# A change to a kernel

A Trainium2 kernel in raw Bass. Each change is traced through the code before it is run; then its result is given, and at the end why.

## The inputs

From the reference program:

~~~python
kernel_name = 'mk_adaln_d2_jaxref_r8_f3b2fb'
~~~

The reference program's inputs, by name, type and shape:

~~~text
L0_attn_x: float32 [2, 1024, 128]
L0_attn_WQ: float32 [128, 128]
L0_attn_WK: float32 [128, 128]
L0_attn_WV: float32 [128, 128]
L0_attn_WO: float32 [128, 128]
L0_ffn_gate_w: float32 [64, 128]
L0_ffn_gate_bias: float32 [64]
L0_ffn_eg_w: float32 [64, 64, 128]
L0_ffn_eu_w: float32 [64, 64, 128]
L0_ffn_ed_w: float32 [64, 128, 64]
L0_ffn_sg_w: float32 [128, 128]
L0_ffn_su_w: float32 [128, 128]
L0_ffn_sd_w: float32 [128, 128]
L0_c: float32 [2, 128]
L0_wmod: float32 [128, 768]
L1_attn_ln0_w: float32 [128]
L1_attn_ln0_b: float32 [128]
L1_attn_ln1_w: float32 [4, 128]
L1_attn_ln1_b: float32 [4, 128]
L1_attn_ln2_w: float32 [4, 128]
L1_attn_ln2_b: float32 [4, 128]
L1_attn_time_decay: float32 [4, 128]
L1_attn_time_first: float32 [4, 128]
L1_attn_tmk: float32 [4, 128]
L1_attn_tmv: float32 [4, 128]
L1_attn_tmr: float32 [4, 128]
L1_attn_Wk: float32 [4, 128, 128]
L1_attn_Wv: float32 [4, 128, 128]
L1_attn_Wr: float32 [4, 128, 128]
L1_attn_Wo: float32 [4, 128, 128]
L1_attn_cmk: float32 [4, 128]
L1_attn_cmr: float32 [4, 128]
L1_attn_Wck: float32 [4, 512, 128]
L1_attn_Wcv: float32 [4, 128, 512]
L1_attn_Wcr: float32 [4, 128, 128]
L1_ffn_gate_w: float32 [128, 8]
L1_ffn_w1: float32 [8, 128, 64]
L1_ffn_w2: float32 [8, 64, 128]
L1_ffn_w3: float32 [8, 128, 64]
L1_c: float32 [2, 128]
L1_wmod: float32 [128, 768]
~~~

## The kernel

This version passes the check below. Parts that the changes do not touch are left out, as marked.

~~~python
import math
from contextlib import ExitStack
import concourse.bass as bass
from concourse import mybir
ALU = mybir.AluOpType
ACT = mybir.ActivationFunctionType
F32 = mybir.dt.float32
BF16 = mybir.dt.bfloat16
AX_X = mybir.AxisListType.X
P = 128
B = 2
S = 1024
T = B * S
NT = T // P
CH = 512
NC = T // CH
H = 16
DK = P // H
HG = 4
NG = B * H // HG
NEG = -1e30
ROWS = 9 * DK
RING = 4
EXP_LN_SET = 6
VECS = ["ln1_w", "ln1_b", "ln2_w", "ln2_b", "time_decay", "time_first", "tmk", "tmv", "tmr", "cmk", "cmr"]
LN1W, LN1B, LN2W, LN2B, DECAY, FIRST, TMK, TMV, TMR, CMK, CMR = range(11)
LAYERS = 4
class Memory:
    def __init__(self, nc, ctx):
        self.nc, self.ctx = nc, ctx
    def sb(self, name, shape, dt=F32):
        return self.ctx.enter_context(self.nc.sbuf_tensor(name, shape, dt))
    def sem(self, name):
        return self.nc.alloc_semaphore(name)
class LnSems:
    def __init__(self, mem):
        self.centred = mem.sem("ln_centred")
        self.squared = mem.sem("ln_squared")
        self.variance = mem.sem("ln_variance")
        self.logged = mem.sem("ln_logged")
        self.rstd = mem.sem("ln_rstd")
        self.scaled = mem.sem("ln_scaled")
def chunk(c, n=CH):
    return slice(c * n, (c + 1) * n)
def load_act_set(nc, act, set_id):
    act.add_instruction(mybir.InstLoadActFuncSet(name=nc.get_next_instruction_name(), act_func_set_id=set_id,
                                                 engine=mybir.EngineType.Activation, ins=[], outs=[]))
def ln_centre(pe, G, n, src, par=None):
    par = n % 2 if par is None else par
    if not isinstance(n, int) or n >= 2:
        pe.wait_ge(G.ln.scaled, n - 1)
    pe.matmul(G.bank[par][:, :], G.centre[:, :], src, start=True, stop=True).then_inc(G.ln.centred, 1)
def ln_variance(pe, G, n, par=None):
    par = n % 2 if par is None else par
    pe.wait_ge(G.ln.squared, n + 1)
    if not isinstance(n, int) or n >= 2:
        pe.wait_ge(G.ln.rstd, n - 1)
    pe.matmul(G.bank[2 + par][:, :], G.mean[:, :], G.sq[:, par, :], start=True, stop=True)\
        .then_inc(G.ln.variance, 1)
def ln_square(act, G, n, par=None):
    par = n % 2 if par is None else par
    act.wait_ge(G.ln.centred, n + 1)
    if not isinstance(n, int) or n >= 2:
        act.wait_ge(G.ln.variance, n - 1)
    act.activation(G.sq[:, par, :], G.bank[par][:, :], ACT.Square).then_inc(G.ln.squared, 1)
def ln_rstd(act, G, n, par=None):
    par = n % 2 if par is None else par
    act.wait_ge(G.ln.variance, n + 1)
    if not isinstance(n, int) or n >= 2:
        act.wait_ge(G.ln.scaled, n - 1)
    act.activation(G.rs[:, par, :], G.bank[2 + par][:, :], ACT.Ln, bias=G.eps[:, 0:1])\
        .then_inc(G.ln.logged, 1)
    act.wait_ge(G.ln.logged, n + 1)
    act.activation(G.rs[:, par, :], G.rs[:, par, :], ACT.Exp, scale=-0.5).then_inc(G.ln.rstd, 1)
def ln_scale(dve, G, n, dst, w, par=None):
    par = n % 2 if par is None else par
    dve.wait_ge(G.ln.rstd, n + 1)
    dve.scalar_tensor_tensor(dst, G.bank[par][:, :], w, G.rs[:, par, :], ALU.mult, ALU.mult)\
        .then_inc(G.ln.scaled, 1)
class Global:
    pass
def stage_setup(nc, G, A):
    mem = G.mem
    with ExitStack() as ctx:
# ... lines 85 to 104 left out
        with nc.Block() as block:
            @block.sync
            def _(sp):
                for c in range(NC):
                    sp.dma_start(x_tok[:, 4 * c:4 * c + 4, :], x_d[:, 4 * c:4 * c + 4, :]).then_inc(x_in[c], 16)
                for i, name in enumerate(["WQ", "WK", "WV", "WO"]):
                    sp.dma_start(w_nat[:, i, :], A["L0_attn_" + name]).then_inc(w_in, 16)
                sp.dma_start(gate_nat[:, :], A["L0_ffn_gate_w"]).then_inc(w_in, 16)
                sp.dma_start(G.gate1[:, :], A["L1_ffn_gate_w"]).then_inc(vec_in, 16)
                sp.dma_start(G.gate_bias[:, :], A["L0_ffn_gate_bias"].rearrange("(o e) -> o e", o=1)
                             .to_broadcast([P, 64])).then_inc(vec_in, 16)
            @block.scalar
            def _(act):
                for i in range(2):
                    with nc.allow_non_contiguous_dma(reason="two columns of 128"):
                        act.dma_start(c_t[:, i, :], A[f"L{i}_c"].rearrange("b p -> p b")).then_inc(c_in, 16)
                    act.dma_start(wmod[:, i, :, :], A[f"L{i}_wmod"].rearrange("k (j m) -> k j m", j=6))\
                        .then_inc(c_in, 16)
                for v, name in enumerate(VECS):
                    act.dma_start(vec_rows[4 * v:4 * v + 4, :], A["L1_attn_" + name]).then_inc(vec_in, 16)
                for v, name in enumerate(["ln0_w", "ln0_b"]):
                    act.dma_start(vec_rows[44 + v:45 + v, :], A["L1_attn_" + name].rearrange("(o c) -> o c", o=1))\
                        .then_inc(vec_in, 16)
# ... lines 128 to 160 left out
            def _(dve):
# ... lines 162 to 194 left out
                for l in range(2):
                    dve.scalar_tensor_tensor(mag[:, l], gates[:, l], -1.0, gates[:, l], ALU.mult, ALU.max)\
                        .then_inc(mod_step, 1)
                dve.tensor_scalar(ones, ones, 1.0, None, ALU.add).then_inc(mod_step, 1)
                dve.wait_ge(mod_step, 5)
                dve.tensor_scalar(mag[:, :, :, :], mag[:, :, :, :], 0.25, None, ALU.max).then_inc(mod_step, 1)
                dve.wait_ge(mod_step, 6)
                for l in range(2):
# ... lines 203 to 270 left out
                def keep(c):
                    for i in range(2):
                        act.wait_ge(qk_psum, 2 * c + i + 1)
                        if c >= 2:
                            act.wait_ge(parts_out[i][c % 2], (16, 48)[i])
                        act.copy(part[:, i, 0, c % 2, :], G.bank[4 + i][:, :]).then_inc(hi_done, 1)
                    act.wait_ge(v_psum, c + 1)
                    for g in range(4):
                        mm = act.copy(G.va[:, 4 * (c // 2) + g, 4 * (c % 2):4 * (c % 2) + 4, :, 0:DK],
                                      G.bank[6][:, :].rearrange("p (t g h d) -> p g t h d", t=4, g=4, h=4)[:, g])
                    mm.then_inc(v_kept, 1)
# ... lines 282 to 306 left out
                        dve.tensor_tensor(part[:, i, 2, c % 2, :], rest[:, i, c % 2, :], part[:, i, 1, c % 2, :],
                                          ALU.subtract).then_inc(lo_done, 1)
                for c in range(NC):
                    b = c // 2
                    ln_scale(dve, G, c, h[:, chunk(c)], ca[:, b:b + 1])
                    dve.wait_ge(G.ln.scaled, c + 1)
                    dve.tensor_scalar(h[:, chunk(c)], h[:, chunk(c)], sa[:, b:b + 1], None, ALU.add)\
                        .then_inc(h_done, 1)
                    if c >= 1:
                        split(c - 1)
                split(NC - 1)
            @block.sync
            def _(sp):
                def store(c):
                    sp.wait_ge(lo_done, 2 * c + 1)
                    sp.dma_start(G.rows_d[0].rearrange("(a d) h t -> (d h) a t", a=3)[:, :, chunk(c)],
                                 part[:, 0, :, c % 2, :]).then_inc(parts_out[0][c % 2], 16)
                    sp.wait_ge(lo_done, 2 * c + 2)
                    for a in range(3):
                        sp.dma_start(G.rows_d[1].rearrange("(r a d) h t -> a (d h) r t", r=3, a=3)[a][:, :, chunk(c)],
                                     part[:, 1, :, c % 2, :]).then_inc(parts_out[1][c % 2], 16)
                store(0)
                store(1)
                for par in range(2):
                    sp.wait_ge(parts_out[0][par], 16)
                    sp.wait_ge(parts_out[1][par], 48)
                sp.wait_ge(G.ones_done, 1)
                load_group(sp, G, 0)
                store(2)
                store(3)
def load_group(sp, G, g):
    heads, tokens = bass.ds(HG * (g % 4), HG), bass.ds((g // 4) * S, S)
    for r in range(3):
        sp.dma_start(G.qa[3 * DK * r:3 * DK * (r + 1), g % RING, :, :], G.rows_d[0][:, heads, tokens])\
            .then_inc(G.qk_in, 16)
    sp.dma_start(G.ka[0:ROWS, g % RING, :, :], G.rows_d[1][:, heads, tokens]).then_inc(G.qk_in, 16)
def stage_attention(nc, G):
    mem = G.mem
    SCALE = 1.0 / math.sqrt(DK)
    PIECES = [(h, i, k0, min(CH, (i + 1) * P - k0), i if k0 == 0 else 4 + i)
              for h in range(HG) for i in range(8) for k0 in range(0, (i + 1) * P, CH)]
    NP = len(PIECES)
    UNITS = [(c, j, p) for c in range(2) for j in range(4 * c + 4) for p in range(2)]
    NU = len(UNITS)
    NQ = NU // 2
    LEAD = 0.84
    reduce_cost = [nk + CH // 4 for _, _, _, nk, _ in PIECES]
    widths = [CH * (c + 1) - max(CH * c, P * j) for c, j, _ in UNITS]
    total_cost, pieces_cost = sum(4 * n for n in widths), sum(reduce_cost)
    SCHED, at, passed, reduced = [], 0, 0, 0
    for u, n in enumerate(widths):
        slots = []
        for cost in (2 * CH, 2 * n, 2 * n if u % 2 else 2 * n):
            passed += cost if slots or u == 0 else 0
            first = at
            while at < NP and reduced < pieces_cost * passed / (LEAD * total_cost):
                reduced += reduce_cost[at]
                at += 1
            slots.append(range(first, at))
        SCHED.append(slots)
    assert at == NP
    TURN = next(u for u in range(NU) if SCHED[u][0].stop == NP) + 2
    PV_C0 = 9
    DEN_C0, OUT_C0 = PV_C0 + 2, PV_C0 + 5
    TAIL_DEN = 2
    with ExitStack() as ctx:
        m = Memory(nc, ctx)
        qa, ka, qk_in = G.qa, G.ka, G.qk_in
        va_g = [m.sb(f"va_g{i}", [P, 8, HG, 32]) for i in range(2)]
        pt = m.sb("pt", [P, 4, 2, CH])
        part_max = m.sb("part_max", [P, HG, 12])
        top = m.sb("top", [P, HG, 8])
        neg = m.sb("neg", [P, 3, HG, 8], BF16)
        neg_rest = m.sb("neg_rest", [P, 2, HG, 8])
        neg_t = m.sb("neg_t", [3 * HG * 8, P], BF16)
        acc = m.sb("acc", [P, 2, CH])
        rden = m.sb("rden", [P, 2, CH])
        v_in = mem.sem("v_in")
        piece_psum, piece_max = mem.sem("piece_psum"), mem.sem("piece_max")
        max_step = mem.sem("max_step")
        neg_turned, neg_kept = mem.sem("neg_turned"), mem.sem("neg_kept")
        neg_in = mem.sem("neg_in")
        score_psum, prob_done, pv_done = mem.sem("score_psum"), mem.sem("prob_done"), mem.sem("pv_done")
        acc_kept, den_psum = mem.sem("acc_kept"), mem.sem("den_psum")
        den_log, den_inv, out_done = mem.sem("den_log"), mem.sem("den_inv"), mem.sem("out_done")
        score_bank = [G.pair[0], G.pair[1]]
        max_bank = [G.bank[4], G.bank[5]]
        acc_bank, misc = G.bank[6], G.bank[7]
        def groups(eng, body):
            body(0, 0, first=True)
            body(1, 1)
            with eng.Fori(1, NG // 2 - 1) as pair:
                for k in range(2):
                    body(2 * pair + k, k)
            body(NG - 2, 0)
            body(NG - 1, 1, last=True)
        with nc.Block() as block:
            @block.sync
            def _(sp):
                def neg_rows(g):
                    sp.wait_ge(neg_kept, g + 1)
                    for a in range(3):
                        sp.dma_start(qa[ROWS + a:ROWS + a + 1, g % RING, :, :].rearrange("o h (t c) -> o (h t) c", c=P),
                                     neg_t[32 * a:32 * a + 32, :]).then_inc(neg_in, 16)
                for g in (1, 2):
                    sp.wait_ge(qk_in, 64 * g)
                    load_group(sp, G, g)
# ... lines 414 to 420 left out
                with sp.Fori(1, NG - 3) as g:
                    scored = NU * g
                    sp.compute_val(scored)
                    sp.wait_ge(qk_in, 64 * (g + 3))
# ... lines 425 to 430 left out
            def _(pool):
                for g in range(2):
                    pool.tensor_copy(va_g[g][:, :, :, :], G.va[:, g, :, :, :]).then_inc(v_in, 1)
                with pool.Fori(1, NG // 2) as pair:
                    for k in range(2):
                        g = 2 * pair + k
                        pool.wait_ge(pv_done, NQ * (g - 1))
                        pool.tensor_copy(va_g[k][:, :, :, :],
                                         G.va[:, bass.ds(g, 1), :, :, :].rearrange("p o t h r -> p (o t) h r"))\
                            .then_inc(v_in, 1)
            @block.tensor
            def _(pe):
                def pieces(g, which):
                    for n in which:
                        h, i, k0, nk, _ = PIECES[n]
                        if not isinstance(g, int) or NP * g + n >= 2:
                            pe.wait_ge(piece_max, NP * g + n - 1)
                        if n == 0:
                            pe.wait_ge(qk_in, 64 * (g + 1))
                        diagonal = k0 + nk == (i + 1) * P
                        bank = max_bank[n % 2]
                        mm = pe.matmul(bank[:, 0:nk], qa[0:ROWS, g % RING, h, chunk(i, P)],
                                       ka[0:ROWS, g % RING, h, k0:k0 + nk], start=True, stop=True)
                        if diagonal:
                            mm = pe.matmul(bank[:, nk - P:nk], G.identb[:, :], G.mask_qk[:, :], start=False, stop=True,
                                           skip_group_check=True)
                        mm.then_inc(piece_psum, 1)
                def scores(g, u):
                    c, j, p = UNITS[u]
                    q0 = max(CH * c, P * j)
                    n = CH * (c + 1) - q0
                    if u == 0:
                        pe.wait_ge(neg_in, 48 * (g + 1))
                    if u >= 2:
                        pe.wait_ge(prob_done, NU * g + u - 1)
                    for k in range(2):
                        out = score_bank[u % 2][:, k, :]
                        diagonal = j >= 4 * c
                        mm = pe.matmul(out[:, 0:n], ka[0:ROWS + 3, g % RING, 2 * p + k, chunk(j, P)],
                                       qa[0:ROWS + 3, g % RING, 2 * p + k, q0:q0 + n], start=True, stop=True)
                        if diagonal:
                            mm = pe.matmul(out[:, 0:P], G.identb[:, :], G.mask_kq[:, :], start=False, stop=True,
                                           skip_group_check=True)
                    mm.then_inc(score_psum, 1)
                def outputs(g, k, q):
                    c, j, _ = UNITS[2 * q]
                    q0 = max(CH * c, P * j)
                    n = CH * (c + 1) - q0
                    pe.wait_ge(prob_done, NU * g + 2 * q + 2)
                    if q == 0:
                        pe.wait_ge(v_in, g + 1)
                    if j == 0 and (not isinstance(g, int) or 2 * g + c):
                        pe.wait_ge(acc_kept, 2 * g + c)
                    for h in range(HG):
                        mm = pe.matmul(acc_bank[32 * h:32 * h + 32, q0 - CH * c:CH], va_g[k][:, j, h, :],
                                       pt[:, 2 * (q % 2) + h // 2, h % 2, 0:n], start=(j == 0),
                                       stop=(j >= 4 * c), skip_group_check=True)
                    mm.then_inc(pv_done, 1)
                def denominators(g, c):
                    pe.wait_ge(acc_kept, 2 * g + c + 1)
                    if not isinstance(g, int) or 2 * g + c:
                        pe.wait_ge(den_log, 2 * g + c)
                    pe.matmul(misc[:, :], G.den_row[:, :], acc[:, c, :], start=True, stop=True).then_inc(den_psum, 1)
                def turn_neg(g):
                    pe.wait_ge(max_step, 6 * (g + 1))
                    pe.transpose(misc[:, :].bitcast(BF16)[0:3 * HG * 8, 0:P], neg[:, :, :, :].rearrange("p a h t -> p (a h t)"),
                                 G.identb[:, :]).then_inc(neg_turned, 1)
                def group(g, k, first=False, last=False):
                    for u in range(NU):
                        if not last:
                            pieces(g + 1, SCHED[u][0])
                            if u == TURN:
                                pe.wait_ge(den_log, 2 * g + 1)
                                turn_neg(g + 1)
                        scores(g, u)
                        if not last:
                            pieces(g + 1, SCHED[u][1])
                        if u % 2 and u >= 3:
                            outputs(g, k, (u - 3) // 2)
                        if not last:
                            pieces(g + 1, SCHED[u][2])
                        if u == DEN_C0:
                            denominators(g, 0)
                        if u == TAIL_DEN and not first:
                            pe.wait_ge(neg_kept, g + 1)
                            denominators(g - 1, 1)
                    outputs(g, k, NQ - 1)
                pieces(0, range(NP))
                turn_neg(0)
                pe.wait_ge(neg_kept, 1)
                groups(pe, group)
                denominators(NG - 1, 1)
            @block.scalar
            def _(act):
                def probabilities(g, u):
                    c, j, p = UNITS[u]
                    n = CH * (c + 1) - max(CH * c, P * j)
                    act.wait_ge(score_psum, NU * g + u + 1)
                    if not isinstance(g, int) or g or u >= 4:
                        act.wait_ge(pv_done, NQ * g + max(0, u // 2 - 1))
                    act.activation(pt[:, u % 4, :, 0:n], score_bank[u % 2][:, :, 0:n], ACT.Exp, scale=SCALE)\
                        .then_inc(prob_done, 1)
                def inverse(g, c):
                    act.wait_ge(den_psum, 2 * g + c + 1)
                    if not isinstance(g, int) or g:
                        act.wait_ge(out_done, 2 * g)
                    act.activation(rden[:, c, :], misc[:, :], ACT.Ln).then_inc(den_log, 1)
                    act.wait_ge(den_log, 2 * g + c + 1)
                    act.activation(rden[:, c, :], rden[:, c, :], ACT.Exp, scale=-1.0).then_inc(den_inv, 1)
                def group(g, k, first=False, last=False):
                    for u in range(NU):
                        probabilities(g, u)
                        if u == DEN_C0 + 1:
                            inverse(g, 0)
                        if u == TAIL_DEN + 1 and not first:
                            inverse(g - 1, 1)
                groups(act, group)
                inverse(NG - 1, 1)
            @block.vector
            def _(dve):
                def pieces(g, which):
                    for n in which:
                        h, i, k0, nk, slot = PIECES[n]
                        dve.wait_ge(piece_psum, NP * g + n + 1)
                        dve.tensor_reduce(part_max[:, h, slot:slot + 1], max_bank[n % 2][:, 0:nk], AX_X, ALU.max)\
                            .then_inc(piece_max, 1)
                def negate(g):
                    dve.wait_ge(piece_max, NP * (g + 1))
                    dve.tensor_tensor(part_max[:, :, 4:8], part_max[:, :, 4:8], part_max[:, :, 8:12], ALU.max)\
                        .then_inc(max_step, 1)
                    dve.wait_ge(max_step, 6 * g + 1)
# ... lines 562 to 572 left out
                def keep_neg(g):
                    dve.wait_ge(neg_turned, g + 1)
                    if not isinstance(g, int) or g:
                        dve.wait_ge(neg_in, 48 * g)
                    dve.tensor_copy(neg_t[:, :], misc[:, :].bitcast(BF16)[0:3 * HG * 8, 0:P]).then_inc(neg_kept, 1)
                def keep_acc(g, c):
                    dve.wait_ge(pv_done, NQ * g + (4, NQ)[c])
                    dve.tensor_copy(acc[:, c, :], acc_bank[:, :]).then_inc(acc_kept, 1)
                def normalise(g, c):
                    dve.wait_ge(den_inv, 2 * g + c + 1)
                    dve.tensor_tensor(G.o[:, g % 4, bass.ds((g // 4) * S + c * CH, CH)], acc[:, c, :], rden[:, c, :],
                                      ALU.mult).then_inc(out_done, 1)
                def group(g, k, first=False, last=False):
                    for u in range(NU):
                        if not last:
                            for which in SCHED[u]:
                                pieces(g + 1, which)
                            if u == TURN:
                                negate(g + 1)
                                keep_neg(g + 1)
                        if u == PV_C0 + 1:
                            keep_acc(g, 0)
                        if u == OUT_C0:
                            normalise(g, 0)
                        if u == 0 and not first:
                            keep_acc(g - 1, 1)
                        if u == TAIL_DEN + 2 and not first:
                            normalise(g - 1, 1)
                pieces(0, range(NP))
                negate(0)
                keep_neg(0)
# ... lines 604 to 606 left out
BIG = 3e38
def stage_router(nc, G):
    mem = G.mem
    E, GROUPS, KEEP_GROUPS, TOP = 64, 8, 4, 6
    PER = E // GROUPS
    with ExitStack() as ctx:
# ... lines 613 to 635 left out
        with nc.Block() as block:
            @block.tensor
            def _(pe):
                def project(c):
                    if c >= 1:
                        pe.wait_ge(x_new, c)
                    for g in range(4):
                        mm = pe.matmul(G.bank[4][:, :], G.wo_t[:, g, :], G.o[:, g, chunk(c)], start=(g == 0), stop=(g == 3))
                    mm.then_inc(wo_psum, 1)
                def logits(c):
                    pe.wait_ge(h_done, c + 1)
                    if c >= 1:
                        pe.wait_ge(exp_done, c)
                    for t in range(4):
                        mm = pe.matmul(G.bank[5][:, chunk(t, E)], G.h[:, chunk(4 * c + t, P)], G.gate0[:, :],
                                       start=True, stop=True)
                    mm.then_inc(logit_psum, 1)
                def turn(c):
                    pe.wait_ge(comb_done, c + 1)
                    if c >= 1:
                        pe.wait_ge(comb_split, 5 * c)
                    for t in range(4):
                        mm = pe.transpose(G.bank[6][0:E, chunk(t, P)], chosen[:, 4 * c + t, :], G.ident[:, :])
                    mm.then_inc(comb_psum, 1)
# ... lines 660 to 671 left out
            def _(act):
                for c in range(NC):
                    ln_square(act, G, n0 + c)
                    ln_rstd(act, G, n0 + c)
                    act.wait_ge(logit_psum, c + 1)
                    act.activation(score[:, 4 * c:4 * c + 4, :],
                                   G.bank[5][:, 0:4 * E].rearrange("p (t e) -> p t e", t=4), ACT.Exp, scale=-1.0)\
                        .then_inc(exp_done, 1)
            @block.vector
            def _(dve):
                count = [0]
                def link(ins):
                    count[0] += 1
                    ins.then_inc(step, 1)
                    dve.wait_ge(step, count[0])
                def residual(c):
                    dve.wait_ge(wo_psum, c + 1)
                    dve.scalar_tensor_tensor(G.x[:, chunk(c)], G.bank[4][:, :], ga[:, c // 2:c // 2 + 1],
                                             G.x[:, chunk(c)], ALU.mult, ALU.add).then_inc(x_new, 1)
                def route(c):
# ... lines 692 to 696 left out
                    link(dve.tensor_tensor(sc, sc, G.gate_bias[:, :].unsqueeze(1).to_broadcast([P, 4, E]), ALU.add))
                    link(dve.tensor_reduce(gmax[:, t4, 0:GROUPS], sc.rearrange("p t (g e) -> p t g e", g=GROUPS), AX_X, ALU.max))
                    for t in range(4 * c, 4 * c + 4):
                        last = dve.max(best[:, t, :], gmax[:, t, 0:GROUPS])
                    link(last)
                    link(dve.tensor_copy(pick[:, t4, 0:KEEP_GROUPS], best[:, t4, 0:KEEP_GROUPS]))
# ... lines 703 to 711 left out
                    for t in range(4 * c, 4 * c + 4):
                        last = dve.max(best6[:, t, :], wide[:, t, 0:E])
                    link(last)
                    link(dve.tensor_copy(pick6[:, t4, 0:TOP], best6[:, t4, 0:TOP]))
# ... lines 716 to 756 left out
            def _(sp):
                for c in range(NC):
                    sp.wait_ge(comb_split, 5 * c + 5)
                    sp.dma_start(G.comb_d[:, :, chunk(c)], part[:, c % 2, :, :]).then_inc(comb_out[c % 2], 16)
                for k in range(2):
                    sp.wait_ge(comb_out[k], 16 * NC // 2)
def stage_experts(nc, G, A):
    mem = G.mem
    STEPS = 33
    with ExitStack() as ctx:
# ... lines 767 to 782 left out
        def steps(eng, body):
            body(0, 0)
            with eng.Fori(0, (STEPS - 3) // 2) as i:
                body(2 * i + 1, 1)
                body(2 * i + 2, 0)
            body(STEPS - 2, 1)
            body(STEPS - 1, 0, last=True)
        def before(s, c):
            return not isinstance(s, int) or 4 * s + c >= 1
        with nc.Block() as block:
            @block.sync
            def _(sp):
                def weights(s, k):
                    e = 2 * (s - 1)
                    for j, name in enumerate(("eg_w", "eu_w")):
                        sp.dma_start(raw[k][:, j, :], A["L0_ffn_" + name].rearrange("e i h -> (e i) h")
                                     [bass.ds(64 * e, P), :]).then_inc(raw_in[k], 16)
                    sp.dma_start(raw[k][:, 2, :].rearrange("h (e i) -> h e i", e=2),
                                 A["L0_ffn_ed_w"][bass.ds(e, 2), :, :].rearrange("e h i -> h e i")).then_inc(raw_in[k], 16)
                def factors(s, k):
                    sp.dma_start(comb6[k][:, :], G.comb_d.rearrange("e a n -> (e a) n")[bass.ds(6 * (s - 1), 6), :])\
                        .then_inc(comb_in[k], 16)
                for j, name in enumerate(("sg_w", "su_w", "sd_w")):
                    sp.dma_start(raw[0][:, j, :], A["L0_ffn_" + name]).then_inc(raw_in[0], 16)
                weights(1, 1)
# ... lines 808 to 819 left out
            def _(pool):
                pool.memset(sel6[:, :], 1.0).then_inc(sel_done, 1)
                pool.memset(one[:, :], 1.0).then_inc(sel_done, 1)
                pool.wait_ge(sel_done, 2)
                pool.affine_select(out=sel6[:, 0:64], in_=sel6[:, 0:64], compare_op=ALU.is_ge, fill=0.0, base=2,
                                   pattern=[[0, 64]], channel_multiplier=-1).then_inc(sel_done, 1)
                pool.affine_select(out=sel6[:, 64:P], in_=sel6[:, 64:P], compare_op=ALU.is_ge, fill=0.0, base=-3,
                                   pattern=[[0, 64]], channel_multiplier=1).then_inc(sel_done, 1)
            @block.tensor
            def _(pe):
                def turn(s, k):
                    pe.wait_ge(raw_in[k], 48 * (s // 2 + 1))
                    pe.wait_ge(w_kept, s)
                    for j in range(3):
                        mm = pe.transpose(t_bank[:, chunk(j, P)], raw[k][:, j, :], G.ident[:, :])
                    mm.then_inc(w_turned, 1)
                def down(s, c, k, first, last):
                    pe.wait_ge(hid_done, 4 * s + c + 1)
                    pe.matmul(y_bank[c][:, :], wt[k][:, 2, :], hid[:, c, :], start=first, stop=last,
                              skip_group_check=True).then_inc(y_psum, 1)
                def step(s, k, last=False):
                    for c in range(NC):
# ... lines 842 to 845 left out
                        pe.matmul(g_bank[:, :], wt[k][:, 0, :], G.h[:, chunk(c)], start=True, stop=True).then_inc(g_psum, 1)
                        if c == 1 and not last:
                            turn(s + 1, 1 - k)
                        if c >= 2:
                            down(s, c - 2, k, isinstance(s, int) and s == 0, last)
                        elif not isinstance(s, int) or s >= 1:
                            down(s - 1, c + 2, 1 - k, isinstance(s, int) and s == 1, False)
                        if before(s, c):
                            pe.wait_ge(gu_done, 4 * s + c)
                        pe.matmul(u_bank[:, :], wt[k][:, 1, :], G.h[:, chunk(c)], start=True, stop=True).then_inc(u_psum, 1)
                        if before(s, c):
                            pe.wait_ge(hid_done, 4 * s + c)
                        if isinstance(s, int) and s == 0:
                            pe.matmul(c_bank[:, :], one[:, 0:P], one[:, :], start=True, stop=True).then_inc(c_psum, 1)
                        else:
                            if c == 0:
                                pe.wait_ge(comb_in[k], 16 * ((s + 1) // 2))
# ... lines 863 to 876 left out
            def _(act):
                def keep_weights(s, k):
                    act.wait_ge(w_turned, s + 1)
                    if not isinstance(s, int) or s >= 2:
                        act.wait_ge(y_psum, 4 * (s - 1))
                    act.copy(wt[k][:, :, :], t_bank[:, 0:3 * P].rearrange("p (j m) -> p j m", j=3)).then_inc(w_kept, 1)
                def step(s, k, last=False):
                    for c in range(NC):
                        act.wait_ge(g_psum, 4 * s + c + 1)
                        if not isinstance(s, int) or 4 * s + c >= 2:
                            act.wait_ge(gu_done, 4 * s + c - 1)
                        act.activation(sg[:, c % 2, :], g_bank[:, :], ACT.Silu).then_inc(silu_done, 1)
                        if c == 1 and not last:
                            keep_weights(s + 1, 1 - k)
                keep_weights(0, 0)
# ... lines 892 to 894 left out
            def _(dve):
                def step(s, k, last=False):
                    for c in range(NC):
                        n = 4 * s + c
                        dve.wait_ge(silu_done, n + 1)
                        dve.wait_ge(u_psum, n + 1)
                        dve.tensor_tensor(gu[:, c % 2, :], sg[:, c % 2, :], u_bank[:, :], ALU.mult).then_inc(gu_done, 1)
                        dve.wait_ge(gu_done, n + 1)
                        dve.wait_ge(c_psum, n + 1)
                        if not isinstance(s, int) or n >= 4:
                            dve.wait_ge(y_psum, n - 3)
                        dve.tensor_tensor(hid[:, c, :], gu[:, c % 2, :], c_bank[:, :], ALU.mult).then_inc(hid_done, 1)
# ... lines 907 to 911 left out
def stage_rwkv_in(nc, G):
    mem = G.mem
    with ExitStack() as ctx:
# ... lines 915 to 921 left out
        CALLS = [(0, 0), (0, 1), (0, 2), (1, 0), (0, 3), (1, 1), (1, 2), (1, 3)]
        with nc.Block() as block:
            @block.tensor
            def _(pe):
                for n, (which, c) in enumerate(CALLS):
                    if which == 1:
                        pe.wait_ge(h_done, c + 1)
                    ln_centre(pe, G, n0 + n, (h if which else G.x)[:, chunk(c)])
                    if n >= 1:
                        ln_variance(pe, G, n0 + n - 1)
                ln_variance(pe, G, n0 + 7)
            @block.scalar
            def _(act):
                for n in range(len(CALLS)):
                    ln_square(act, G, n0 + n)
                    if n >= 1:
                        ln_rstd(act, G, n0 + n - 1)
                ln_rstd(act, G, n0 + 7)
            @block.vector
            def _(dve):
                for n, (which, c) in enumerate(CALLS):
                    bb = c // 2
                    if which == 0:
                        ln_scale(dve, G, n0 + n, h[:, chunk(c)], ca[:, bb:bb + 1])
                        dve.wait_ge(G.ln.scaled, n0 + n + 1)
                        dve.tensor_scalar(h[:, chunk(c)], h[:, chunk(c)], sa[:, bb:bb + 1], None, ALU.add).then_inc(h_done, 1)
                    else:
                        ln_scale(dve, G, n0 + n, G.r[:, chunk(c)], w)
                        dve.wait_ge(G.ln.scaled, n0 + n + 1)
                        dve.tensor_scalar(G.r[:, chunk(c)], G.r[:, chunk(c)], b, None, ALU.add).then_inc(G.r_done, 1)
def stage_rwkv(nc, G, A):
    mem = G.mem
    WK, WV, WR, WO, WCR, WCK, WCV = 0, 1, 2, 3, 4, 5, 9
    NB = 13
    STEPS = 13
    with ExitStack() as ctx:
# ... lines 958 to 986 left out
        def seq(b, q):
            return slice(b * S + q * CH, b * S + (q + 1) * CH)
        with nc.Block() as block:
            @block.sync
            def _(sp):
                with sp.Fori(0, LAYERS) as l:
                    sp.wait_ge(w_turned, 4 * l)
                    one = bass.ds(l, 1)
                    for i, name in enumerate(("Wk", "Wv", "Wr", "Wo", "Wcr")):
                        sp.dma_start(raw[:, i, :], A["L1_attn_" + name][one].rearrange("o a c -> (o a) c"))\
                            .then_inc(w_in, 16)
                    sp.dma_start(raw[:, WCK:WCK + 4, :],
                                 A["L1_attn_Wck"][one].rearrange("o (j f) c -> f (o j) c", f=P)).then_inc(w_in, 16)
                    sp.dma_start(raw[:, WCV:WCV + 4, :].rearrange("p j f -> p (j f)"),
                                 A["L1_attn_Wcv"][one].rearrange("o c f -> (o c) f")).then_inc(w_in, 16)
            @block.tensor
            def _(pe):
                def turn(l):
                    pe.wait_ge(w_in, 112 * (l + 1))
                    pe.wait_ge(relu_done, 16 * l)
                    pe.wait_ge(r_new, 4 * l)
                    for i in range(NB):
                        mm = pe.transpose(G.bank[4 + i // 4][:, chunk(i % 4, P)], raw[:, i, :], G.ident[:, :])
                        if i % 4 == 3 or i == NB - 1:
                            mm.then_inc(w_turned, 1)
                def time_mix(l, b):
# ... lines 1013 to 1019 left out
                    for q in range(2):
                        ch = 4 * l + 2 * b + q
                        pe.wait_ge(mix1, ch + 1)
                        if b == 0 and q == 0:
                            pe.wait_ge(w_kept, 4 * (l + 1))
                        pe.wait_ge(k_kept, ch)
# ... lines 1026 to 1031 left out
                def output(l, b):
                    for q in range(2):
                        pe.wait_ge(wd, STEPS * (2 * l + b + 1))
                        if b == 0:
                            pe.wait_ge((k_kept, v_kept)[q], 4 * l + 4)
                        else:
                            pe.wait_ge(relu_done, 8 * (2 * l + 1))
                        pe.matmul(G.bank[4 + q][:, :], wt[:, WO, :], rw[:, chunk(q)], start=True, stop=True)\
# ... lines 1040 to 1048 left out
                def channel_mix(l, b):
                    u = 2 * l + b
                    def up(q, j):
                        if 4 * q + j >= 2:
                            pe.wait_ge(relu_done, 8 * u + 4 * q + j - 1)
                        pe.matmul(G.bank[4 + j % 2][:, :], wt[:, WCK + j, :], mix[:, 0, q, :], start=True, stop=True)\
                            .then_inc(f_psum, 1)
                    def down(q, j):
                        pe.wait_ge(kf_done, 8 * u + 4 * q + j + 1)
                        if j == 0:
                            if b == 0:
                                pe.wait_ge(sr_done, 2 * l + 2)
                            else:
                                pe.wait_ge(r_new, 4 * l + 2)
                        mm = pe.matmul(G.bank[6 + q][:, :], wt[:, WCV + j, :], kf[:, j, q, :], start=(j == 0), stop=(j == 3))
                        if j == 3:
                            mm.then_inc(kv_psum, 1)
# ... lines 1066 to 1104 left out
                def decays(u):
                    act.wait_ge(wd, STEPS * u + 2)
                    act.activation(e1b[:, :], e1b[:, :], ACT.Exp).then_inc(wa, 1)
                    act.wait_ge(wp, 3 * u + 1)
                    act.activation(e2b[:, :], e2b[:, :], ACT.Exp).then_inc(wa, 1)
                def weights(u):
                    act.wait_ge(wd, STEPS * u + 4)
                    act.activation(e1[:, :], e1[:, :], ACT.Exp).then_inc(wa, 1)
                    act.wait_ge(wd, STEPS * u + 5)
                    act.activation(e2[:, :], e2[:, :], ACT.Exp).then_inc(wa, 1)
                def inverse(u):
                    act.wait_ge(wd, STEPS * u + 11)
                    act.activation(e1[:, :], e1[:, :], ACT.Ln).then_inc(wa, 1)
                    act.wait_ge(wa, 6 * u + 5)
                    act.activation(e1[:, :], e1[:, :], ACT.Exp, scale=-1.0).then_inc(wa, 1)
                def relus(u, q):
                    for j in range(4):
                        f = 8 * u + 4 * q + j
                        act.wait_ge(f_psum, f + 1)
                        if 4 * q + j >= 2:
                            act.wait_ge(kf_done, f - 1)
                        else:
                            act.wait_ge(kf_done, 8 * u)
                        act.activation(rl[:, j % 2, :], G.bank[4 + j % 2][:, :], ACT.Relu).then_inc(relu_done, 1)
                def gate(u):
                    act.wait_ge(cr_psum, u + 1)
                    act.activation(sc[:, :, :], pair[:, 2:4, :], ACT.Sigmoid).then_inc(sc_done, 1)
                    load_act_set(nc, act, EXP_LN_SET)
                def norm2(l, b):
                    n = n0 + 8 * l + 4 + 2 * b
                    for q in range(2):
                        ln_square(act, G, n + q, q)
                    for q in range(2):
                        ln_rstd(act, G, n + q, q)
# ... lines 1139 to 1161 left out
                def recurrence(l, b):
                    u = 2 * l + b
                    pool.wait_ge(wd, STEPS * u + 1)
                    pool.tensor_tensor(e2b[:, :], k_s[:, b, :], pp[:, 1:S + 1], ALU.subtract).then_inc(wp, 1)
                    pool.wait_ge(wa, 6 * u + 4)
                    pool.tensor_tensor(n2[:, :], e2[:, :], v_s[:, b, :], ALU.mult).then_inc(wp, 1)
                    pool.wait_ge(wd, STEPS * u + 9)
                    pool.tensor_tensor(e1[:, :], e1[:, :], bb[:, 0:S], ALU.mult).then_inc(wp, 1)
                def squares(u, q):
                    for j in range(4):
                        f = 8 * u + 4 * q + j
                        pool.wait_ge(relu_done, f + 1)
                        if q == 0 and j == 0:
                            pool.wait_ge(kv_psum, 2 * u)
                        pool.tensor_tensor(kf[:, j, q, :], rl[:, j % 2, :], rl[:, j % 2, :], ALU.mult).then_inc(kf_done, 1)
# ... lines 1177 to 1191 left out
            def _(dve):
                def normed(l, b, q, n, w, bias, hs):
                    ln_scale(dve, G, n, hp[:, b, 1 + q * CH:1 + (q + 1) * CH], vv[:, w:w + 1], q)
                    dve.wait_ge(G.ln.scaled, n + 1)
                    h = hp[:, b, 1 + q * CH:1 + (q + 1) * CH]
                    dve.tensor_scalar(h, h, vv[:, bias:bias + 1], None, ALU.add).then_inc(h_step, 1)
                    dve.wait_ge(h_step, hs + 1)
                    before = hp[:, b, q * CH:(q + 1) * CH]
                    dve.tensor_tensor(diff[:, q, :], h, before, ALU.subtract).then_inc(h_step, 1)
                    dve.wait_ge(h_step, hs + 2)
                    return before
                def time_mix(l, b):
                    for q in range(2):
                        ch = 4 * l + 2 * b + q
                        before = normed(l, b, q, n0 + 8 * l + 2 * b + q, LN1W, LN1B, 16 * l + 4 * b + 2 * q)
                        if b == 0:
                            dve.wait_ge(kv_psum, 4 * l)
                        else:
                            dve.wait_ge(r_psum, ch - 1)
                        for i, tm in enumerate((TMK, TMV, TMR)):
                            last = dve.scalar_tensor_tensor(mix[:, i, q, :], diff[:, q, :], vv[:, tm:tm + 1], before,
                                                            ALU.mult, ALU.add)
                        last.then_inc(mix1, 1)
                def recurrence(l, b):
# ... lines 1216 to 1219 left out
                    dve.wait_ge(k_kept, 4 * l + 2 * b + 2)
                    dve.tensor_tensor_scan(nxt, w.to_broadcast([P, S]), k, -1e38, ALU.add, ALU.max).then_inc(wd, 1)
                    dve.wait_ge(wd, at + 1)
                    dve.scalar_tensor_tensor(e1b[:, :], prev, w, nxt, ALU.add, ALU.subtract).then_inc(wd, 1)
                    dve.scalar_tensor_tensor(qq[:, :], k, first, prev, ALU.add, ALU.max).then_inc(wd, 1)
                    dve.wait_ge(wd, at + 3)
                    dve.tensor_tensor(e1[:, :], prev, qq[:, :], ALU.subtract).then_inc(wd, 1)
                    dve.scalar_tensor_tensor(e2[:, :], k, first, qq[:, :], ALU.add, ALU.subtract).then_inc(wd, 1)
                    dve.wait_ge(v_kept, 4 * l + 2 * b + 2)
                    dve.wait_ge(wa, 6 * u + 2)
                    dve.tensor_tensor(d1[:, :], e2b[:, :], v, ALU.mult).then_inc(wd, 1)
                    dve.wait_ge(wd, at + 6)
                    dve.tensor_tensor_scan(aa[:, 1:S + 1], e1b[:, :], d1[:, :], 0.0, ALU.mult, ALU.add).then_inc(wd, 1)
                    dve.tensor_tensor_scan(bb[:, 1:S + 1], e1b[:, :], e2b[:, :], 0.0, ALU.mult, ALU.add).then_inc(wd, 1)
                    dve.wait_ge(wd, at + 7)
                    dve.wait_ge(wa, 6 * u + 3)
                    dve.tensor_tensor(qq[:, :], e1[:, :], aa[:, 0:S], ALU.mult).then_inc(wd, 1)
                    dve.wait_ge(wp, 3 * u + 2)
                    dve.wait_ge(wd, at + 9)
                    dve.tensor_tensor(qq[:, :], qq[:, :], n2[:, :], ALU.add).then_inc(wd, 1)
                    dve.wait_ge(wp, 3 * u + 3)
                    dve.tensor_tensor(e1[:, :], e1[:, :], e2[:, :], ALU.add).then_inc(wd, 1)
                    dve.wait_ge(wd, at + 10)
                    dve.wait_ge(sr_done, u + 1)
                    dve.tensor_tensor(qq[:, :], qq[:, :], sr[:, b, :], ALU.mult).then_inc(wd, 1)
                    dve.wait_ge(wd, at + 12)
                    dve.wait_ge(wa, 6 * u + 6)
                    dve.tensor_tensor(rw[:, :], qq[:, :], e1[:, :], ALU.mult).then_inc(wd, 1)
# ... lines 1248 to 1264 left out
                def gated(l, b):
                    u = 2 * l + b
                    dve.wait_ge(sc_done, u + 1)
                    for q in range(2):
                        dve.wait_ge(kv_psum, 2 * u + q + 1)
                        dve.tensor_tensor(kvs[:, q, :], sc[:, q, :], G.bank[6 + q][:, :], ALU.mult).then_inc(kv_step, 1)
                        dve.wait_ge(kv_step, 2 * u + q + 1)
                        dve.tensor_tensor(G.r[:, seq(b, q)], G.r[:, seq(b, q)], kvs[:, q, :], ALU.add).then_inc(r_new, 1)
# ... lines 1273 to 1277 left out
                with dve.Fori(0, LAYERS) as l:
# ... lines 1279 to 1282 left out
                    for i in range(2, 4):
                        dve.wait_ge(w_turned, 4 * l + i + 1)
                        dve.tensor_copy(wt[:, 4 * i:4 * i + (4 if i == 2 else 1), :].rearrange("p j m -> p (j m)"),
                                        G.bank[4 + i][:, 0:(4 if i == 2 else 1) * P]).then_inc(w_kept, 1)
                    dve.wait_ge(vec_done, 2 * l + 2)
                    time_mix(l, 0)
# ... lines 1289 to 1295 left out
def stage_last(nc, G, A, out):
    mem = G.mem
    E, TOP = 8, 2
    PAIRS = E // 2
    with ExitStack() as ctx:
# ... lines 1301 to 1325 left out
        NN = PAIRS * NC
# ... lines 1327 to 1329 left out
            def _(sp):
                for dst, name in ((w1, "w1"), (w3, "w3")):
                    sp.dma_start(dst[:, :, :], A["L1_ffn_" + name].rearrange("e d h -> d e h")).then_inc(w_in, 16)
                sp.dma_start(w2[:, :, :], A["L1_ffn_w2"].rearrange("(p e) h d -> (e h) p d", e=2)).then_inc(w_in, 16)
                sp.wait_ge(split_done, 5)
                sp.dma_start(G.comb1_d[:, :, :], part[:, :, :]).then_inc(comb_out, 16)
                sp.wait_ge(comb_out, 16)
                sp.dma_start(comb6[:, :, :], G.comb1_d.rearrange("(p e) a n -> (e a) p n", e=2)).then_inc(comb_in, 16)
                for c in range(NC):
                    sp.wait_ge(o_kept, c + 1)
                    sp.dma_start(out_d[:, 4 * c:4 * c + 4, :], o_tok[:, 4 * c:4 * c + 4, :]).then_inc(o_out, 16)
                sp.wait_ge(o_out, 16 * NC)
            @block.gpsimd
            def _(pool):
                pool.memset(sel6[:, :], 1.0).then_inc(sel_done, 1)
                pool.wait_ge(sel_done, 1)
                pool.affine_select(out=sel6[:, 0:64], in_=sel6[:, 0:64], compare_op=ALU.is_ge, fill=0.0, base=2,
                                   pattern=[[0, 64]], channel_multiplier=-1).then_inc(sel_done, 1)
                pool.affine_select(out=sel6[:, 64:P], in_=sel6[:, 64:P], compare_op=ALU.is_ge, fill=0.0, base=-3,
                                   pattern=[[0, 64]], channel_multiplier=1).then_inc(sel_done, 1)
            @block.tensor
            def _(pe):
                def logits(c):
                    pe.wait_ge(h_done, c + 1)
                    for t in range(4 * c, 4 * c + 4):
                        mm = pe.matmul(G.bank[4][:, chunk(t, E)], G.h[:, chunk(t, P)], G.gate1[:, :], start=True, stop=True)
                    mm.then_inc(logit_psum, 1)
                def down(n):
                    c = n % NC
                    pe.wait_ge(hid_done, n + 1)
                    pe.matmul(G.bank[c][:, :], w2[:, n // NC, :], hid[:, n % 2, :], start=(n < NC), stop=(n >= NN - NC),
                              skip_group_check=True).then_inc(y_psum, 1)
# ... lines 1362 to 1404 left out
                def silu(n):
                    act.wait_ge(gs_done, n + 1)
                    act.activation(sg[:, n % 2, :], gs[:, n % 2, :], ACT.Silu).then_inc(silu_done, 1)
# ... lines 1408 to 1418 left out
                def link(ins):
                    count[0] += 1
                    ins.then_inc(step, 1)
                    dve.wait_ge(step, count[0])
# ... lines 1423 to 1463 left out
                def join(n):
                    dve.wait_ge(silu_done, n + 1)
                    dve.wait_ge(us_done, n + 1)
                    if n >= 2:
                        dve.wait_ge(y_psum, n - 1)
                    dve.tensor_tensor(hid[:, n % 2, :], sg[:, n % 2, :], us[:, n % 2, :], ALU.mult).then_inc(hid_done, 1)
# ... lines 1470 to 1486 left out
def dump(nc, G, out, buf):
    s = G.mem.sem("dumped")
    with nc.Block() as block:
        @block.sync
        def _(sp):
            sp.dma_start(out.rearrange("b s c -> (b s c)").rearrange("(p n) -> p n", p=P), buf).then_inc(s, 16)
            sp.wait_ge(s, 16)
def build(nc, A, out, stop=99):
    G = Global()
    with ExitStack() as ctx:
        mem = G.mem = Memory(nc, ctx)
        psum = ctx.enter_context(nc.psum_tensor("psum", [P, 8, CH], F32))
# ... lines 1499 to 1523 left out
        G.comb_d = nc.dram_tensor("comb_parts", [64, 3, T], BF16).ap()
        G.psum3 = psum
        G.comb1_d = nc.dram_tensor("comb1_parts", [8, 3, T], BF16).ap()
        G.rows_d = [nc.dram_tensor("rows_q", [3 * DK, H, T], BF16).ap(),
                    nc.dram_tensor("rows_k", [ROWS, H, T], BF16).ap()]
# ... lines 1529 to 1562 left out
_INS = ['L0_attn_x', 'L0_attn_WQ', 'L0_attn_WK', 'L0_attn_WV', 'L0_attn_WO', 'L0_ffn_gate_w', 'L0_ffn_gate_bias',
# ... lines 1564 to 1568 left out
def kernel(**inputs):
    import numpy as _np
    import concourse.bacc as _bacc
    from concourse.bass_utils import run_bass_kernel_spmd as _run
    nc = _bacc.Bacc("TRN2", target_bir_lowering=False, num_devices=1)
    arrays, aps = {}, {}
    for name in _INS:
        arrays["in_" + name] = _np.ascontiguousarray(inputs[name])
        aps[name] = nc.dram_tensor("in_" + name, arrays["in_" + name].shape, F32, kind="ExternalInput").ap()
    out = nc.dram_tensor("out_x", (B, S, P), F32, kind="ExternalOutput").ap()
    build(nc, aps, out)
    return _run(nc, [arrays], core_ids=[0]).results[0]["out_x"]
~~~

## The check

Each version is built for the chip and then run in the instruction-level simulator with its race detector on. The run must end, and the outputs must be finite and agree with the reference within bounds. A version can fail by a data race, a semaphore race, a deadlock, NaN or inf, wrong values, a read of memory that it has not written, or a refusal by the build. The simulator fills memory that was never written with NaN and refuses most reads of bytes that still belong to an earlier tile.

## Change 1, to the kernel above

~~~diff
--- before.py
+++ after.py
@@ -349,7 +349,7 @@
     UNITS = [(c, j, p) for c in range(2) for j in range(4 * c + 4) for p in range(2)]
     NU = len(UNITS)
     NQ = NU // 2
-    LEAD = 0.84
+    LEAD = 1.0
     reduce_cost = [nk + CH // 4 for _, _, _, nk, _ in PIECES]
     widths = [CH * (c + 1) - max(CH * c, P * j) for c, j, _ in UNITS]
     total_cost, pieces_cost = sum(4 * n for n in widths), sum(reduce_cost)
~~~

### Trace

1. The diff has one hunk. In `stage_attention`, `LEAD = 0.84` becomes `LEAD = 1.0`. No buffer or semaphore is named. `LEAD` feeds the `while` that fills `SCHED`, and from `SCHED` comes `TURN`. These place `pieces(g + 1, ...)` (banks 4 and 5, `piece_psum`, `piece_max`) and the calls `turn_neg`, `negate` and `keep_neg` (bank 7, `max_step`, `neg_turned`, `neg_kept`).

2. Constants. Per head, i = 0..3 gives nk 128, 256, 384, 512. Each i = 4..7 gives 512 plus one of 128, 256, 384, 512. That is 12 pieces, so NP = 48. Reduce costs per head are 256+384+512+640 = 1792, plus 4*640, plus 256+384+512+640, for 6144. `pieces_cost` = 24576, and the last piece costs 640.

3. Units. c = 0 has widths 512, 384, 256, 128, each twice (2560). c = 1 has ten of 512, then 384, 256, 128, each twice (6656). NU = 24, the sum is 9216, and `total_cost` = 36864. The target is now passed * 24576/36864 = passed * 2/3.

4. How `passed` grows: at u = 0 all three costs are added, 1024 + 4n. For later u the first slot adds nothing, because `slots` is empty, and the other two add 2n each. After u = 0 it is 3072, and at the end it is 1024 + 36864 = 37888.

5. Does `assert at == NP` still hold? The last piece is taken when 23936 < passed * 2/3, that is passed > 35904. The final 37888 exceeds this, so the assertion closes and the build gets past that line.

6. First trip: u = 0, slot 0 has target 682.7. `reduced` goes 0, 256, 640, 1152, so three pieces, range(0, 3). This is an ordinary slot.

7. Where does the last piece fall? Working back from 37888: `passed` is 37376 on entering u = 23, 36864 on entering u = 22, and 35840 on entering u = 21 (width 256). Slot 0 of u = 21 has target 23893.3, below 23936, so piece 47 is not taken and its stop is at most 47. Slot 1 has passed = 36352 and target 24234.7, so piece 47 goes in. The first u with `SCHED[u][0].stop == NP` is therefore 22, where the range is empty with stop 48.

8. `TURN` = 22 + 2 = 24. As a comparison with 0.84: the threshold is 23936 * 0.84 * 1.5 = 30159. On entering u = 17 `passed` is 29696 and slot 1 makes it 30720. The first u is 18 and TURN was 20, inside the loop.

9. Is u = 24 ever reached? Both the PE and DVE `group` run `for u in range(NU)`, u = 0..23. `if u == TURN` is never true on either engine. The waits `den_log, 2 * g + 1` and `max_step, 6 * (g + 1)`, the transpose, `negate(g + 1)` and `keep_neg(g + 1)` all vanish for groups 1 to 7. Both engines drop them alike, so no half pair remains inside group 0.

10. Who still increments `neg_kept`? Only `keep_neg`, now called only as `keep_neg(0)`, so it ends at 1. `neg_rows(g)` begins with `sp.wait_ge(neg_kept, g + 1)`. For g = 0 it issues three DMAs and `neg_in` reaches 48. For g = 1 it needs 2. Part of the sync body is left out, but the printed helper holds that wait.

11. PE group 0: `scores(0, 0)` waits for `neg_in` 48 and gets it. Group 0 can run through `outputs(0, 0, 11)`. PE group 1: `pieces(2, SCHED[0][0])` issues its first three pieces, then `scores(1, 0)` runs `pe.wait_ge(neg_in, 96)`. Reaching 96 needs rows for group 1, hence `neg_kept` 2, which nobody produces. PE stops.

12. Followers: ACT waits for `score_psum` 25 in `probabilities(1, 0)`. DVE waits in `pieces(2, ...)` for the fourth piece, which PE would issue only after the scores. None of them can release PE.

13. Could a race arise earlier? Group 1's pieces still wait on `piece_max` n - 1 before reusing a bank, and DVE waits `piece_psum`. With `negate(1)` absent, `part_max` is overwritten by group 2's first pieces. Their PE matmuls waited on `piece_max` of group 1's later reductions, which orders those writes. Bank 7 in group 0 is used only by `denominators(0, 0)` after `neg_kept` 1 was waited for. These close.

14. The certain fault on every schedule is the missing group-1 negation: a wait for 96 on a semaphore that stays at 48. The forecast is a deadlock.

Verdict before the run: it deadlocks (chance of passing: 2 in 100).

### Result

The version deadlocked.

~~~text
DeadlockException: Deadlock detected!
simulate(): machine quiescent with 52 timeline(s) still parked — deadlock:
  core 0 I-1083: parked on SemWait { wait: SyncWait { sync_type: semaphore, id: 150, ant_name: Some("neg_in"), wait_mode: sem_ge_imm, wait_value: Some(96), wait_reg: None }, receive_overhead_ns: 29 }
  core 0 I-1106: parked on DeviceAc
~~~

## Trying a fix

Steps 8 to 11 found it: `TURN` becomes 24 while `NU` is 24, so `neg_kept` stays 1 and I-1083 parks on `neg_in` 96, the wait of `scores(1, 0)`. The second entry is cut. This repair keeps `TURN` inside the loop, after the last piece; capping it serves both engines.

~~~diff
--- before.py
+++ after.py
@@ -366,5 +366,5 @@
         SCHED.append(slots)
     assert at == NP
-    TURN = next(u for u in range(NU) if SCHED[u][0].stop == NP) + 2
+    TURN = min(next(u for u in range(NU) if SCHED[u][0].stop == NP) + 2, NU - 1)
     PV_C0 = 9
     DEN_C0, OUT_C0 = PV_C0 + 2, PV_C0 + 5
~~~

`TURN` becomes 23. Piece 47 is issued in slot 1 of u = 21, so `negate` can finish. `den_log` reaches 2g + 1 after u = 10 without needing the turn, and `denominators(g, 1)` waits for `neg_kept` g + 2 before it reuses `misc`. `keep_neg` waits for `neg_turned`, hence for `negate`, before `part_max` is rewritten. `LEAD` stays 1.0. The remaining risk is an ordering in the left-out sync lines that relied on the earlier turn. Chance of passing: 93 in 100.

The patched version passed the check.

The run confirms that the cap ends the deadlock with `LEAD = 1.0` kept; the patched version was not run on a chip. It cures the fault: the turn is emitted again, at u = 23. It gives up one of the two units of distance that `+ 2` kept after u = 22. The forecast's "after u = 10" is loose: `inverse(g, 0)` runs at `DEN_C0 + 1`, which is u = 12, still before the turn.

## Why change 1 failed

The deciding rule is in the code: a wait needs an emitted increment, and a call under `if u == TURN` is emitted only for a `TURN` below `NU`. Before the change `TURN` was 20, inside the loop.

A chip would hang too; the Trainium skill's "Debugging Trainium Hangs" names unsatisfiable semaphore waits as a cause. No chip run exists.

The trace in hindsight. The forecast of a deadlock was right. Steps 7 to 9 decided it, and step 11 named the exact wait. The recounted totals (48 pieces, 24576, 36864, 37888) and the old `TURN` of 20 hold.

Step 13 is false in "Bank 7 in group 0 is used only by `denominators(0, 0)`": `inverse(0, 0)` on ACT also reads `misc[:, :]`, after `act.wait_ge(den_psum, 2 * g + c + 1)`, so the close stands. Step 10 rested partly on the sync body, of which lines are left out; the deadlock shows that nothing there supplies the missing increments. The patched version passed with `TURN` capped at 23 and nothing else changed, which bears the cause out.

To carry over. When a tuning constant shifts a build-time schedule, compute every trigger index derived from it, offset included, and check that it stays inside the loop that compares against it. An assertion that all pieces are placed does not show that the step after them is emitted.
